# Reordering of the second routing's gate, place and dispatch steps, of the Silu work, and of the first group's final combine

A Trainium2 kernel in raw Bass, reviewed for correctness before it was run.

## The reference

~~~python
import numpy as np
import jax
import jax.numpy as jnp
def _softmax(x, axis=-1):
    return jax.nn.softmax(x, axis=axis)
def _gelu(x):
    return jax.nn.gelu(x, approximate=True)
def _silu(x):
    return jax.nn.silu(x)
def _sigmoid(x):
    return jax.nn.sigmoid(x)
def _layernorm(x, axis=-1, eps=1e-05):
    m = jnp.mean(x, axis=axis, keepdims=True)
    v = jnp.var(x, axis=axis, keepdims=True)
    return (x - m) / jnp.sqrt(v + eps)
def _scatter_add(tgt, idx, src, axis=0):
    return tgt.at[idx].add(src)
def _segment_sum(src, seg, n):
    return jax.ops.segment_sum(src, seg, n)
kernel_name = 'mk_decoder_preln_d1_seqx_r8_f31f26'
def setup_inputs(seed: int=0):
    np.random.seed(seed)
    _w = jnp.asarray
    def _rec_inputs():
        import jax
        import jax.numpy as jnp
        _rk = jax.random.key(seed)
        x = -0.0003929 + 0.9999 * jax.random.normal(jax.random.fold_in(_rk, 1), (16, 128, 128), jnp.float32)
        _lenS = 128 - jax.random.randint(jax.random.fold_in(_rk, 7), (16,), 0, max(1, 128 // 4) + 1, jnp.int32)
        _lenS2 = 128 - jax.random.randint(jax.random.fold_in(_rk, 8), (16,), 0, max(1, 128 // 4) + 1, jnp.int32)
        _ctx_512P = jax.random.normal(jax.random.fold_in(_rk, 11), (16, 16, 64), jnp.float32)
        _ctx_512c = jax.random.dirichlet(jax.random.fold_in(_rk, 511), 0.3 * jnp.ones((16,), jnp.float32), (16, 128))
        _ctx_512t = jnp.einsum('bsk,bkd->bsd', _ctx_512c, _ctx_512P)
        _ctx_512t = _ctx_512t * jax.lax.rsqrt(jnp.mean(jnp.square(_ctx_512t)) + 1e-12) * 0.953939
        ctx_512 = 4.13588e-05 + 0.999923 * (_ctx_512t + 0.3 * jax.random.normal(jax.random.fold_in(_rk, 611), (16, 128, 64), jnp.float32))
        return (x, ctx_512)
    x, ctx_512 = _rec_inputs()
    def _L0_attn_setup():
        import jax, jax.numpy as jnp
        import numpy as np
        D_MODEL, STATE, N_EXP, VOCAB = (128, 16, 4, 4000)
        B, L = (4, 256)
        EPS = 1e-05
        key = jax.random.key(seed)
        ks = jax.random.split(key, 20)
        d, s, e, f = (D_MODEL, STATE, N_EXP, 4 * D_MODEL)
        sc = 0.02
        inp = {'x': jax.random.normal(ks[0], (B, L, d), jnp.float32), 'A_log': jnp.log(jax.random.uniform(ks[1], (d, s)) * 0.9 + 0.1), 'D_param': jnp.ones((d,), jnp.float32), 'Wd': jax.random.normal(ks[2], (d, d)) * sc, 'bd': jnp.zeros((d,)), 'WB': jax.random.normal(ks[3], (d, s)) * sc, 'bB': jnp.zeros((s,)), 'WC': jax.random.normal(ks[4], (d, s)) * sc, 'bC': jnp.zeros((s,)), 'Wr': jax.random.normal(ks[5], (d, e)) * sc, 'br': jnp.zeros((e,)), 'up_w': jax.random.normal(ks[6], (e, d, f)) * sc, 'up_b': jnp.zeros((e, f)), 'down_w': jax.random.normal(ks[7], (e, f, d)) * sc, 'down_b': jnp.zeros((e, d)), 'ln_w': jnp.ones((d,)), 'ln_b': jnp.zeros((d,))}
        return inp
    _L0_attn_all = _L0_attn_setup()
    _L0_attn_in = {k: v for k, v in _L0_attn_all.items() if k in ('A_log', 'D_param', 'Wd', 'bd', 'WB', 'bB', 'WC', 'bC', 'Wr', 'br', 'up_w', 'up_b', 'down_w', 'down_b', 'ln_w', 'ln_b')}
    del _L0_attn_all
    def _L0_xattn_setup():
        import jax, jax.numpy as jnp
        import numpy as np
        B, LQ, LK = (8, 256, 256)
        QD, KD, VD = (128, 64, 64)
        key = jax.random.key(seed)
        ks = jax.random.split(key, 9)
        s = 0.02
        return {'query': jax.random.normal(ks[0], (B, LQ, QD), jnp.float32), 'key': jax.random.normal(ks[1], (B, LK, KD), jnp.float32), 'value': jax.random.normal(ks[2], (B, LK, VD), jnp.float32), 'Wq': jax.random.normal(ks[3], (QD, QD), jnp.float32) * s, 'bq': jnp.zeros((QD,), jnp.float32), 'Wk': jax.random.normal(ks[4], (KD, QD), jnp.float32) * s, 'bk': jnp.zeros((QD,), jnp.float32), 'Wv': jax.random.normal(ks[5], (VD, QD), jnp.float32) * s, 'bv': jnp.zeros((QD,), jnp.float32)}
    _L0_xattn_all = _L0_xattn_setup()
    _L0_xattn_in = {k: v for k, v in _L0_xattn_all.items() if k in ('Wq', 'bq', 'Wk', 'bk', 'Wv', 'bv')}
    del _L0_xattn_all
    def _L0_ffn_setup():
        import jax, jax.numpy as jnp
        import numpy as np
        TOP_K = 2
        CAP_FACTOR = 1.25
        EPS = 1.1920929e-07
        key = jax.random.key(seed)
        ks = jax.random.split(key, 6)
        B, S, D, E, H = (8, 256, 128, 8, 512)
        return {'hidden_states': jax.random.normal(ks[0], (B, S, D), jnp.float32), 'wg': jax.random.normal(ks[1], (D, E), jnp.float32) * 0.02, 'fc1_w': jax.random.normal(ks[2], (E, H, D), jnp.float32) * 0.02, 'fc1_b': jnp.zeros((E, H), jnp.float32), 'fc2_w': jax.random.normal(ks[3], (E, H, D), jnp.float32) * 0.02, 'fc2_b': jnp.zeros((E, D), jnp.float32), 'ln_gamma': jnp.ones((D,), jnp.float32), 'ln_beta': jnp.zeros((D,), jnp.float32)}
    _L0_ffn_all = _L0_ffn_setup()
    _L0_ffn_in = {k: v for k, v in _L0_ffn_all.items() if k in ('wg', 'fc1_w', 'fc1_b', 'fc2_w', 'fc2_b', 'ln_gamma', 'ln_beta')}
    del _L0_ffn_all
    return {'x': x, 'ctx_512': ctx_512, 'L0_attn_A_log': _L0_attn_in['A_log'], 'L0_attn_D_param': _L0_attn_in['D_param'], 'L0_attn_Wd': _L0_attn_in['Wd'], 'L0_attn_bd': _L0_attn_in['bd'], 'L0_attn_WB': _L0_attn_in['WB'], 'L0_attn_bB': _L0_attn_in['bB'], 'L0_attn_WC': _L0_attn_in['WC'], 'L0_attn_bC': _L0_attn_in['bC'], 'L0_attn_Wr': _L0_attn_in['Wr'], 'L0_attn_br': _L0_attn_in['br'], 'L0_attn_up_w': _L0_attn_in['up_w'], 'L0_attn_up_b': _L0_attn_in['up_b'], 'L0_attn_down_w': _L0_attn_in['down_w'], 'L0_attn_down_b': _L0_attn_in['down_b'], 'L0_attn_ln_w': _L0_attn_in['ln_w'], 'L0_attn_ln_b': _L0_attn_in['ln_b'], 'L0_xattn_Wq': _L0_xattn_in['Wq'], 'L0_xattn_bq': _L0_xattn_in['bq'], 'L0_xattn_Wk': _L0_xattn_in['Wk'], 'L0_xattn_bk': _L0_xattn_in['bk'], 'L0_xattn_Wv': _L0_xattn_in['Wv'], 'L0_xattn_bv': _L0_xattn_in['bv'], 'L0_ffn_wg': _L0_ffn_in['wg'], 'L0_ffn_fc1_w': _L0_ffn_in['fc1_w'], 'L0_ffn_fc1_b': _L0_ffn_in['fc1_b'], 'L0_ffn_fc2_w': _L0_ffn_in['fc2_w'], 'L0_ffn_fc2_b': _L0_ffn_in['fc2_b'], 'L0_ffn_ln_gamma': _L0_ffn_in['ln_gamma'], 'L0_ffn_ln_beta': _L0_ffn_in['ln_beta']}
def reference(x, ctx_512, L0_attn_A_log, L0_attn_D_param, L0_attn_Wd, L0_attn_bd, L0_attn_WB, L0_attn_bB, L0_attn_WC, L0_attn_bC, L0_attn_Wr, L0_attn_br, L0_attn_up_w, L0_attn_up_b, L0_attn_down_w, L0_attn_down_b, L0_attn_ln_w, L0_attn_ln_b, L0_xattn_Wq, L0_xattn_bq, L0_xattn_Wk, L0_xattn_bk, L0_xattn_Wv, L0_xattn_bv, L0_ffn_wg, L0_ffn_fc1_w, L0_ffn_fc1_b, L0_ffn_fc2_w, L0_ffn_fc2_b, L0_ffn_ln_gamma, L0_ffn_ln_beta):
    import jax
    import jax.numpy as jnp
    def _L0_attn_ref(x, A_log, D_param, Wd, bd, WB, bB, WC, bC, Wr, br, up_w, up_b, down_w, down_b, ln_w, ln_b):
        import jax, jax.numpy as jnp
        import numpy as np
        D_MODEL, STATE, N_EXP, VOCAB = (128, 16, 4, 4000)
        B, L = (4, 256)
        EPS = 1e-05
        Bb, Ll, d = x.shape
        delta = jax.nn.softplus(jnp.einsum('bld,de->ble', x, Wd) + bd)
        Bm = jnp.einsum('bld,ds->bls', x, WB) + bB
        Cm = jnp.einsum('bld,ds->bls', x, WC) + bC
        A = -jnp.exp(A_log)
        def step(h, inps):
            x_t, d_t, B_t, C_t = inps
            bar_A = jnp.exp(jnp.minimum(d_t[:, :, None] * A, 2.0))
            bar_B = jnp.clip(d_t[:, :, None] * B_t[:, None, :], -2.0, 2.0)
            h = jnp.clip(bar_A * h + bar_B * x_t[:, :, None], -100.0, 100.0)
            y = jnp.sum(h * C_t[:, None, :], axis=-1) + x_t * D_param
            return (h, y)
        h0 = jnp.zeros((Bb, d, STATE), x.dtype)
        xs = (jnp.swapaxes(x, 0, 1), jnp.swapaxes(delta, 0, 1), jnp.swapaxes(Bm, 0, 1), jnp.swapaxes(Cm, 0, 1))
        _, ys = jax.lax.scan(step, h0, xs)
        ssm_out = jnp.swapaxes(ys, 0, 1)
        flat = ssm_out.reshape(-1, d)
        routing = jax.nn.softmax(flat @ Wr + br, axis=1)
        top1_w = jnp.max(routing, axis=1)
        top1_i = jnp.argmax(routing, axis=1)
        hid = jax.nn.silu(jnp.einsum('nd,edf->enf', flat, up_w) + up_b[:, None, :])
        all_out = jnp.einsum('enf,efd->end', hid, down_w) + down_b[:, None, :]
        sel = jnp.take_along_axis(jnp.swapaxes(all_out, 0, 1), top1_i[:, None, None], axis=1)[:, 0, :]
        moe_out = (sel * top1_w[:, None]).reshape(Bb, Ll, d)
        out = ssm_out + moe_out
        mu = jnp.mean(out, axis=-1, keepdims=True)
        var = jnp.mean((out - mu) ** 2, axis=-1, keepdims=True)
        return (out - mu) * jax.lax.rsqrt(var + EPS) * ln_w + ln_b
    def _L0_xattn_ref(query, key, value, Wq, bq, Wk, bk, Wv, bv):
        import jax, jax.numpy as jnp
        import numpy as np
        B, LQ, LK = (8, 256, 256)
        QD, KD, VD = (128, 64, 64)
        q = jnp.einsum('bld,de->ble', query, Wq) + bq
        k = jnp.einsum('bld,de->ble', key, Wk) + bk
        v = jnp.einsum('bld,de->ble', value, Wv) + bv
        scores = jnp.einsum('bqe,bke->bqk', q, k)
        attn = jax.nn.softmax(scores, axis=-1)
        out = jnp.einsum('bqk,bke->bqe', attn, v)
        return out
    def _L0_ffn_ref(hidden_states, wg, fc1_w, fc1_b, fc2_w, fc2_b, ln_gamma, ln_beta):
        import jax, jax.numpy as jnp
        import numpy as np
        TOP_K = 2
        CAP_FACTOR = 1.25
        EPS = 1.1920929e-07
        B, S, D = hidden_states.shape
        E = wg.shape[1]
        N = B * S
        k = TOP_K
        C = k * int(CAP_FACTOR * ((N + E - 1) // E))
        x = hidden_states.reshape(N, D)
        scores = jax.nn.softmax(x @ wg, axis=-1)
        gates, idx = jax.lax.top_k(scores, k)
        gates = gates / jnp.clip(jnp.sum(gates, -1, keepdims=True), EPS)
        masks = jax.nn.one_hot(idx, E, dtype=jnp.int32)
        counts = masks.sum(0)
        offsets = jnp.concatenate([jnp.zeros((1, E), jnp.int32), jnp.cumsum(counts, 0)[:-1]], 0)
        loc = jnp.cumsum(masks, 0) - 1 + offsets[None]
        loc_sel = (loc * masks).sum(-1)
        keep = loc_sel < C
        gates = gates * keep.astype(gates.dtype)
        pos = jnp.where(keep, idx * C + loc_sel, E * C)
        xk = jnp.broadcast_to(x[:, None, :], (N, k, D)).reshape(N * k, D)
        buf = jnp.zeros((E * C + 1, D), x.dtype).at[pos.reshape(-1)].set(xk)
        disp = buf[:E * C].reshape(E, C, D)
        h = jax.nn.silu(jnp.einsum('ecd,ehd->ech', disp, fc1_w) + fc1_b[:, None, :])
        y = jnp.einsum('ech,ehd->ecd', h, fc2_w) + fc2_b[:, None, :]
        ybuf = jnp.concatenate([y.reshape(E * C, D), jnp.zeros((1, D), y.dtype)], 0)
        combined = jnp.sum(gates[..., None] * ybuf[pos], axis=1)
        res = hidden_states + combined.reshape(B, S, D)
        mu = jnp.mean(res, -1, keepdims=True)
        var = jnp.var(res, -1, keepdims=True)
        return (res - mu) * jax.lax.rsqrt(var + 1e-05) * ln_gamma + ln_beta
    x = x + _L0_attn_ref(_layernorm(x, axis=-1), L0_attn_A_log, L0_attn_D_param, L0_attn_Wd, L0_attn_bd, L0_attn_WB, L0_attn_bB, L0_attn_WC, L0_attn_bC, L0_attn_Wr, L0_attn_br, L0_attn_up_w, L0_attn_up_b, L0_attn_down_w, L0_attn_down_b, L0_attn_ln_w, L0_attn_ln_b)
    x = x + _L0_xattn_ref(_layernorm(x, axis=-1), ctx_512, ctx_512, L0_xattn_Wq, L0_xattn_bq, L0_xattn_Wk, L0_xattn_bk, L0_xattn_Wv, L0_xattn_bv)
    x = x + _L0_ffn_ref(_layernorm(x, axis=-1), L0_ffn_wg, L0_ffn_fc1_w, L0_ffn_fc1_b, L0_ffn_fc2_w, L0_ffn_fc2_b, L0_ffn_ln_gamma, L0_ffn_ln_beta)
    return x
_drawn_inputs = setup_inputs
def setup_inputs(seed=0):
    import zlib
    import numpy as np
    out = dict(_drawn_inputs(seed))
    spreads = {'L0_attn_D_param': (1.0, 0.2),
     'L0_attn_bd': (0.0, 0.8),
     'L0_attn_bB': (0.0, 0.1),
     'L0_attn_bC': (0.0, 0.1),
     'L0_attn_br': (0.0, 0.573),
     'L0_attn_up_b': (0.0, 0.8),
     'L0_attn_down_b': (0.0, 0.472),
     'L0_attn_ln_w': (1.0, 0.2),
     'L0_attn_ln_b': (0.0, 0.1),
     'L0_xattn_bq': (0.0, 0.8),
     'L0_xattn_bk': (0.0, 0.8),
     'L0_xattn_bv': (0.0, 0.1),
     'L0_ffn_fc1_b': (0.0, 0.8),
     'L0_ffn_fc2_b': (0.0, 0.351),
     'L0_ffn_ln_gamma': (1.0, 0.2),
     'L0_ffn_ln_beta': (0.0, 0.1)}
    factors = {'L0_attn_Wr': 3.909,
     'L0_attn_up_w': 6.103,
     'L0_attn_down_w': 5.659,
     'L0_xattn_Wq': 7.942,
     'L0_xattn_Wk': 7.441,
     'L0_ffn_fc1_w': 4.603,
     'L0_ffn_fc2_w': 4.184}
    for name, (base, spread) in spreads.items():
        noise = np.random.default_rng([zlib.crc32(name.encode()), seed]).standard_normal(out[name].shape)
        drawn = base * np.exp(spread * noise) if base else spread * noise
        out[name] = jnp.asarray(drawn.astype(out[name].dtype))
    for name, factor in factors.items():
        out[name] = (out[name] * factor).astype(out[name].dtype)
    return out
~~~

## The kernel before

This version passed the check below.

Parts that the change does not touch are left out, as marked.

~~~python
from contextlib import ExitStack
import concourse.bass as bass
from concourse import mybir
ALU = mybir.AluOpType
ACT = mybir.ActivationFunctionType
AX = mybir.AxisListType
F32 = mybir.dt.float32
BF16 = mybir.dt.bfloat16
U32 = mybir.dt.uint32
I32 = mybir.dt.int32
P = 128
TILES = 16
GT = 4
G = TILES // GT
GW = GT * P
TOKENS = TILES * P
NS = 16
UNITS = G * NS
CTXD = 64
E1 = 4
E2 = 8
FT = 4
HID = FT * P
NROW = 2 * NS + 1
CAP = 2 * int(1.25 * ((TOKENS + E2 - 1) // E2))
CT = CAP // P
SLOTS = E2 * CAP
HALF = CAP // 2
QN = SLOTS // GW
ROW = P + 1
NOWHERE = 0x7F000000
EPS = 1e-5
GATE_EPS = 1.1920929e-07
CLIP_DB = 2.0
CLIP_H = 100.0
LOW = -3.0e38
C_UPB, C_FCB, C_BD, C_D, C_BQ, C_BK = 0, 16, 48, 49, 50, 51
NVEC = 52
A_RING, A_BATCH, HC_RING = 8, 4, 3
PRE0 = -NS
def pre_at(k, step):
    g, r = divmod(k - PRE0 - step, NS)
    return g if r == 0 and 0 <= g < G else None
def mix_at(k, step):
    g, r = divmod(k - NS - 1 - step, NS)
    return g if r == 0 and 0 <= g < G else None
KV_SLOTS = [[NS * (g + 1) + r for r in (10, 14, 15)] for g in range(G - 2)]
# ... lines 48 to 51 left out
LATE_STEPS = {0: 0, 1: 0, 2: 1, 3: 1, 4: 2, 5: 3, 6: 4, 7: 5, 9: 6, 10: 6, 11: 7, 12: 8, 13: 9, 14: 10, 15: 11,
              16: 12, 17: 13, 18: 13, 19: 14, 20: 15, 21: 16}
LATE_PLACES = 20
# ... lines 55 to 62 left out
FC_SLOT = 7
FIRST_SLOT = PRE0
LAST_SLOT = NS * G + 22 + LATE_STEPS[21]
def decoder_layer(nc, x, ctx, A_log, D_param, Wd, bd, WB, bB, WC, bC, Wr, br, up_w, up_b, down_w,
                  down_b, ln_w, ln_b, Wq, bq, Wk, bk, Wv, bv, wg, fc1_w, fc1_b, fc2_w, fc2_b,
                  ln_gamma, ln_beta, out):
    with ExitStack() as st:
        def sb(name, shape, dt=F32):
            return st.enter_context(nc.sbuf_tensor(name, shape, dt))
        def sem(name):
            return st.enter_context(nc.semaphore(name))
# ... lines 74 to 116 left out
        slots_in = nc.dram_tensor("slots_in", [SLOTS, ROW], F32)
        y_rows = nc.dram_tensor("y_rows", [2 * TOKENS, P], F32)
# ... lines 119 to 177 left out
        bank = [st.enter_context(nc.psum_tensor(f"bank{i}", [P, GW], F32)) for i in range(8)]
        B_BANK, C_BANK, MIX_BANK, DOWN_BANK, PRE_BANK, ATT_BANK = 0, 1, 2, 5, 6, 7
        UP_BANKS = (3, 4)
# ... lines 181 to 217 left out
        N_CONST = 13
        at = {}
        def grp(t, g):
            return t[:, g * GW:(g + 1) * GW]
        def gsl(g):
            return slice(g * GT, (g + 1) * GT)
        def count_bank(g):
# ... lines 225 to 228 left out
        def _(v):
# ... lines 230 to 234 left out
            def link(ins):
                v.wait_ge(dve_done, do(ins))
            def ln_stats(src, g, k):
                for j in range(GT):
                    do(v.bn_stats(stats[:, g * GT + j, :], src[:, g * GT + j, :]))
# ... lines 240 to 244 left out
                at["vpe", k, g] = n[0]
            def ln_apply(dst, src, g, k):
                v.wait_ge(rstd_done[k], g + 1)
                v.wait_ge(dve_done, at["vpe", k, g])
# ... lines 249 to 364 left out
            def rank(g, k):
# ... lines 366 to 374 left out
                do(v.tensor_tensor(dif[:, k, sl, 8:10], mx[:, k, sl, 0:2], top.to_broadcast([P, GT, 2]),
                                   ALU.subtract))
                at["dif", k, g] = n[0]
                v.wait_ge(dve_done, n[0])
                do(v.tensor_copy(ixf[:, k, sl, 0:2], ix[:, k, sl, 0:2]))
                at["ixf", k, g] = n[0]
            def one_hot(dst, g, k, r):
                return v.tensor_tensor(dst, ixf[:, k, gsl(g), r:r + 1].to_broadcast([P, GT, 8]),
                                       iota8[:].unsqueeze(1).to_broadcast([P, GT, 8]), ALU.is_equal)
            def route_first(g):
                v.wait_ge(lg_ps[0], g + 1)
                v.wait_ge(ld_w2, 16 * N_W2)
                do(v.tensor_tensor(lg[:, 0, gsl(g), 0:E1],
                                   bank[MIX_BANK][:, 0:GT * E1].rearrange("p (i e) -> p i e", e=E1),
                                   br_b[:].unsqueeze(1).to_broadcast([P, GT, E1]), ALU.add))
                at["lg", 0, g] = n[0]
                rank(g, 0)
            def inverse_sum(g, k):
                sl = gsl(g)
                v.wait_ge(ex_done[k], g + 1)
                v.wait_ge(dve_done, at["ixf", k, g])
                link(v.tensor_reduce(zs[:, k, sl], ex[:, k, sl, 0:8], AX.X, ALU.add))
                link(v.reciprocal(rz[:, k, sl], zs[:, k, sl]))
            def gate_first(g):
                sl = gsl(g)
                inverse_sum(g, 0)
                link(one_hot(gate[:, sl, :], g, 0, 0))
                do(v.tensor_tensor(gate[:, sl, :], gate[:, sl, :],
                                   rz[:, 0, sl].unsqueeze(2).to_broadcast([P, GT, 8]), ALU.mult))
                at["gate", g] = n[0]
            def add_expert(g, e):
                v.wait_ge(dn_ps, (g * E1 + e + 1) * GT)
                v.wait_ge(init_done, g + 1)
                v.wait_ge(dve_done, at["acc", g, e - 1] if e else at["gate", g])
                for j in range(GT):
                    i = g * GT + j
                    do(v.scalar_tensor_tensor(acc[:, i, :], bank[DOWN_BANK][:, j * P:(j + 1) * P],
                                              gate[:, i, e:e + 1], acc[:, i, :], ALU.mult, ALU.add))
                at["acc", g, e] = n[0]
            def row_max(g):
                v.wait_ge(sc_ps, g + 1)
                do(v.tensor_reduce(nmx[:, gsl(g)], tiles3(bank[ATT_BANK][:]), AX.X, ALU.max, negate=True))
                at["nmx", g] = n[0]
            def add_attention(g):
                v.wait_ge(p_done, g + 1)
                link(v.reciprocal(rps[:, gsl(g)], psums[:, gsl(g)]))
                v.wait_ge(o_ps, g + 1)
                v.wait_ge(biased[4], g + 1)
                for j in range(GT):
                    i = g * GT + j
                    do(v.scalar_tensor_tensor(x_tok[:, i, :], bank[ATT_BANK][:, j * P:(j + 1) * P],
                                              rps[:, i:i + 1], x_tok[:, i, :], ALU.mult, ALU.add))
                at["x2", g] = n[0]
                v.wait_ge(dve_done, n[0])
            def number_tokens(g):
                do(v.tensor_copy(xrow[:, gsl(g), P:P + 1].bitcast(I32), token[:, gsl(g)].unsqueeze(2)))
                at["row", g] = n[0]
            def route_second(g):
                v.wait_ge(lg_ps[1], g + 1)
                do(v.tensor_copy(lg[:, 1, gsl(g), :],
                                 bank[ATT_BANK][:, 0:GT * E2].rearrange("p (i e) -> p i e", e=E2)))
                at["lg", 1, g] = n[0]
                rank(g, 1)
            def gate_second(g):
                sl = gsl(g)
                inverse_sum(g, 1)
                link(v.tensor_tensor(g2[:, sl, :], ex[:, 1, sl, 8:10],
                                     rz[:, 1, sl].unsqueeze(2).to_broadcast([P, GT, 2]), ALU.mult))
                link(v.tensor_tensor(den[:, sl], g2[:, sl, 0], g2[:, sl, 1], ALU.add))
                link(v.tensor_scalar_max(den[:, sl], den[:, sl], GATE_EPS))
                link(v.reciprocal(den[:, sl], den[:, sl]))
                do(v.tensor_tensor(g2[:, sl, :], g2[:, sl, :], den[:, sl].unsqueeze(2).to_broadcast([P, GT, 2]),
                                   ALU.mult))
                for r in range(2):
                    link(one_hot(oh[:, r, sl, :], g, 1, r))
                do(v.tensor_copy(oh_bf[:, :, sl, :], oh[:, :, sl, :]))
                at["oh", g] = n[0]
            def places(g):
                sl = gsl(g)
                v.wait_ge(cum_ps, g + 1)
                cum = bank[count_bank(g)][:, 0:2 * GT * 8].rearrange("p (r i e) -> p r i e", r=2, i=GT)
                tot = bank[count_bank(g)][:, 2 * GT * 8:4 * GT * 8].rearrange("p (r i e) -> p r i e", r=2, i=GT)
                for j in range(GT):
                    i = g * GT + j
                    link(v.tensor_tensor(off[:, i + 1, :, :], off[:, i, :, :], tot[:, :, j, :], ALU.add))
                link(v.tensor_scalar_add(loc[:, :, sl, :], cum, -1.0))
                at["cum", g] = n[0]
                for r in range(2):
                    do(v.tensor_tensor(loc[:, r, sl, :], loc[:, r, sl, :], off[:, sl, r, :], ALU.add))
                v.wait_ge(dve_done, n[0])
                choose(sl)
                at["pos", g] = n[0]
            def keep_second(sl, seen):
                first = off[:, seen:seen + 1, 0, :].to_broadcast([P, sl.stop - sl.start, 8])
                link(v.tensor_tensor(ahead[:, sl, :], oh[:, 1, sl, :], first, ALU.mult))
                link(v.tensor_reduce(aheads[:, sl], ahead[:, sl, :], AX.X, ALU.add))
                link(v.tensor_tensor(aheads[:, sl], aheads[:, sl], locs[:, 1, sl], ALU.add))
                link(v.tensor_scalar(keep[:, 1, sl], aheads[:, sl], CAP - 0.5, None, ALU.is_lt))
            def choose(sl):
                for r in range(2):
                    do(v.tensor_tensor(loc[:, r, sl, :], loc[:, r, sl, :], oh[:, r, sl, :], ALU.mult))
                v.wait_ge(dve_done, n[0])
                for r in range(2):
                    do(v.tensor_reduce(locs[:, r, sl], loc[:, r, sl, :], AX.X, ALU.add))
                v.wait_ge(dve_done, n[0])
                do(v.tensor_scalar(keep[:, 0, sl], locs[:, 0, sl], CAP - 0.5, None, ALU.is_lt))
                keep_second(sl, sl.stop)
                do(v.scalar_tensor_tensor(pos[:, 0, sl], ixf[:, 1, sl, 0], float(CAP), locs[:, 0, sl],
                                          ALU.mult, ALU.add))
                link(v.scalar_tensor_tensor(pos[:, 1, sl], ixf[:, 1, sl, 1], float(CAP), locs[:, 1, sl],
                                            ALU.mult, ALU.subtract))
                link(v.tensor_scalar_add(pos[:, 1, sl], pos[:, 1, sl], float(CAP - 1)))
                link(v.scalar_tensor_tensor(pos[:, :, sl], pos[:, :, sl], -float(SLOTS), keep[:, :, sl],
                                            ALU.add, ALU.mult))
                link(v.tensor_scalar_add(posu[:, :, sl], pos[:, :, sl], float(SLOTS)))
            def around(k):
                for e in range(E1):
                    if (g := mix_at(k, 4 * e + 9)) is not None:
                        add_expert(g, e)
                if (g := pre_at(k, 0)) is not None:
                    v.wait_ge(ld_x[g], 16)
                    ln_stats(x_tok, g, 0)
                if (g := pre_at(k, 1)) is not None:
                    ln_apply(xn, x_tok, g, 0)
                    if g == 0:
                        decays()
                if (g := pre_at(k, 4)) is not None:
                    split_rows(g)
                if (g := pre_at(k, 12)) is not None:
                    bound_drive(g)
                if (g := pre_at(k, 13)) is not None:
                    bound_state(g)
                if (g := pre_at(k, 15)) is not None:
                    decide(g)
                if (g := mix_at(k, 1)) is not None:
                    route_first(g)
                if (g := mix_at(k, 4)) is not None:
                    gate_first(g)
                if (g := att_at(k, 0)) is not None:
                    v.wait_ge(dve_done, at["acc", g, E1 - 1])
                    ln_stats(acc, g, 1)
                if (g := att_at(k, 1)) is not None:
                    ln_center(g, 0)
# ... lines 518 to 521 left out
                if (g := att_at(k, 3)) is not None:
                    ln_stats(x_tok, g, 2)
                if (g := att_at(k, 4)) is not None:
                    ln_apply(xn, x_tok, g, 2)
                if (g := att_at(k, 9)) is not None:
                    row_max(g)
                if (g := att_at(k, 13)) is not None:
                    add_attention(g)
                    ln_stats(x_tok, g, 3)
                if (g := att_at(k, 14)) is not None:
                    ln_apply(xn, x_tok, g, 3)
                    number_tokens(g)
                if (g := att_at(k, 17)) is not None:
                    route_second(g)
                if (g := att_at(k, 19)) is not None:
                    gate_second(g)
                if (g := att_at(k, 21)) is not None:
                    places(g)
            def slot(k, clipped=False):
                if 0 <= k + 1 < UNITS and k >= 0:
                    drive(k + 1)
                if 0 <= k < UNITS:
                    scan(k, clipped)
                if 1 <= k <= UNITS:
                    read_out(k - 1)
                around(k)
            link(v.memset(lg[:], LOW))
            link(v.memset(off[:, 0, :, :], 0.0))
            for k in range(FIRST_SLOT, 0):
                slot(k)
            drive(0)
            for g in range(G):
                flag = v.value_load(flags[0:1, g:g + 1], min_val=0, max_val=1)
                before = n[0]
# ... lines 556 to 562 left out
            for k in range(UNITS, LAST_SLOT + 1):
                slot(k)
            keep_second(slice(0, TILES), TILES)
            for r in range(2):
                link(v.tensor_tensor(g2[:, :, r], g2[:, :, r], keep[:, r, :], ALU.mult))
            at["gates"] = n[0]
            def destinations(e):
                v.wait_ge(ld_xe[e % 2], 16 * (e // 2 + 1))
                link(v.tensor_scalar(second[:], slot_no[:], off[:, TILES, 0, e:e + 1], float(TOKENS),
                                     ALU.is_ge, ALU.mult))
                link(v.tensor_tensor(dest[:, e, :], xe_tok[:, e % 2, :, P].bitcast(I32), second[:], ALU.add))
                at["dest", e] = n[0]
            def take_out(t):
                q = t // GT
                v.wait_ge(dn2_ps, t + 1)
                if t % GT == 0 and q >= 2:
                    v.wait_ge(y_sent[q % 2], 16 * GT * (q // 2))
                do(v.tensor_tensor(yslot[:, q % 2, t % GT * P:(t % GT + 1) * P], bank[4 + t % 2][:, 0:P],
                                   fb_b[:, t // CT, :], ALU.add))
                at["yslot", t] = n[0]
            v.wait_ge(ld_fb, 16)
            for e in range(E2 + 1):
                if e < E2:
                    destinations(e)
                if e:
                    for t in range(CT * (e - 1), CT * e):
                        take_out(t)
            for g in range(G):
                v.wait_ge(acc_done, g + 1)
                for r, src in enumerate((first_y, second_y)):
                    v.wait_ge(weighted, GT * (2 * g + r + 1))
                    link(v.tensor_tensor(acc[:, gsl(g), :], acc[:, gsl(g), :], src[:, gsl(g), :], ALU.add))
                ln_stats(acc, g, 4)
                ln_center(g, 2)
                at["centered", g] = n[0]
            v.wait_ge(biased[3], G)
            v.wait_ge(rstd_done[4], G)
            ln_scale_add(acc, G - 1)
            at["out"] = n[0]
        @block.sync
        def _(sp):
            def load(dst, src, done):
                sp.dma_start(dst, src).then_inc(done, 16)
            def everywhere(t, k):
                return t.rearrange("(o d) -> o d", o=1).broadcast_to([P, k])
            load(x_tok[:, gsl(0), :], x[gsl(0)].rearrange("b t d -> t b d"), ld_x[0])
            for dst, src in ((wd_sb[:], Wd), (Alog_sb[:], A_log), (wbc_sb[:, 0:NS], WB), (wbc_sb[:, NS:2 * NS], WC),
                             (bbc_b[:, 0:NS], everywhere(bB, NS)), (bbc_b[:, NS:2 * NS], everywhere(bC, NS))):
                load(dst, src, ld_w)
            for k, t in enumerate((ln_w, ln_b, ln_gamma, ln_beta, bv)):
                load(affine[:, k, :], everywhere(t, P), ld_affine)
            load(x_tok[:, gsl(1), :], x[gsl(1)].rearrange("b t d -> t b d"), ld_x[1])
            load(fc1raw, fc1_w.rearrange("e (t p) d -> p e t d", p=P), ld_fc)
            load(w1[:], up_w.rearrange("e d f -> d e f"), ld_moe1)
            load(w2[:], down_w.rearrange("e (t p) d -> p e t d", p=P), ld_moe1)
            sp.wait_ge(const_done, N_CONST)
            load(bias1[0:E1, :], down_b, ld_moe1)
            load(wr_sb[:], Wr, ld_w2)
            load(br_b[:], everywhere(br, E1), ld_w2)
            load(wq_sb[:], Wq, ld_w2)
            load(wk_sb[:], Wk, ld_w2)
# ... lines 624 to 626 left out
            for g in range(2, G):
                load(x_tok[:, gsl(g), :], x[gsl(g)].rearrange("b t d -> t b d"), ld_x[g])
            load(fc2[:], fc2_w.rearrange("e (t p) d -> p e t d", p=P), ld_fc)
            for q in range(QN):
                load(slots_in[q * GW:(q + 1) * GW, :].rearrange("(p r) d -> p r d", p=P), blank, zeroed)
            for q in range(2 * G):
                load(y_rows[q * GW:(q + 1) * GW, :].rearrange("(p r) d -> p r d", p=P), blank[:, :, 0:P], zeroed)
            sp.wait_ge(up_ps, G * E1 * FT)
            sp.dma_start(fb_b, fc2_b.rearrange("(o e) d -> o e d", o=1).broadcast_to([P, E2, P])).then_inc(ld_fb, 16)
            sp.wait_ge(scattered, 16 * 2 * TILES)
            for e in range(E2):
                if e >= 2:
                    sp.wait_ge(xeT_ps, e - 1)
                    sp.wait_ge(dve_done, at["dest", e - 2])
                sp.dma_start(xe_tok[:, e % 2, :, :], slots_in[e * CAP:(e + 1) * CAP, :].rearrange(
                    "(j p) d -> p j d", p=P)).then_inc(ld_xe[e % 2], 16)
            for k in range(2):
                sp.wait_ge(y_sent[k], 16 * GT * (QN // 2))
            for g in range(G):
                for r, dst in enumerate((first_y, second_y)):
                    sp.dma_start(dst[:, gsl(g), :], y_rows[r * TOKENS + g * GW:r * TOKENS + (g + 1) * GW, :]
                                 .rearrange("(j p) d -> p j d", p=P)).then_inc(ld_y[g], 16)
            for g in range(G):
                if g < G - 1:
                    sp.wait_ge(fin_done, 2 * (g + 1))
                else:
                    sp.wait_ge(dve_done, at["out"])
                sp.dma_start(out[gsl(g)].rearrange("b t d -> t b d"), acc[:, gsl(g), :]).then_inc(stored, 16)
            sp.wait_ge(stored, 16 * G)
        @block.gpsimd
        def _(pool):
# ... lines 658 to 693 left out
            def add_bias(g, w):
                pool.tensor_tensor(x_tok[:, gsl(g), :], x_tok[:, gsl(g), :],
                                   affine[:, w, :].unsqueeze(1).to_broadcast([P, GT, P]), ALU.add
                                   ).then_inc(biased[w], 1)
            def inverse_root(g, k):
                pool.wait_ge(dve_done, at["vpe", k, g])
                pool.tensor_tensor(rstd[:, gsl(g)], vpe[:, gsl(g)], nhalf[:], ALU.pow).then_inc(rstd_done[k], 1)
            def dispatch(r, i):
                pool.indirect_dma_start(slots_in[:], bass.IndirectOffsetOnAxis(ap=posu[:, r, i:i + 1], axis=0),
                                        xrow[:, i, :], None, bounds_check=SLOTS - 1,
                                        oob_is_err=False).then_inc(scattered, 16)
            def add_state(k):
                g = k // NS
                if k % NS == 0:
                    pool.wait_ge(y_started, g + 1)
                else:
                    pool.wait_ge(summed, k)
                pool.wait_ge(dve_done, at["hc", k])
                pool.tensor_tensor(grp(yD, g), grp(yD, g), hc[:, k % HC_RING, :], ALU.add).then_inc(summed, 1)
            for k in range(FIRST_SLOT, LAST_SLOT + 1):
                if 0 <= k - 1 < UNITS:
# ... lines 715 to 721 left out
                if (g := pre_at(k, 7)) is not None:
                    pool.wait_ge(sp_ln, g + 1)
                    pool.wait_ge(relu_done, g + 1)
                    pool.tensor_tensor(grp(delta, g), grp(delta, g), z1[:], ALU.add).then_inc(delta_done, 1)
                if (g := pre_at(k, 8)) is not None:
                    pool.wait_ge(delta_done, g + 1)
                    pool.wait_ge(xT_done[0], g + 1)
                    pool.tensor_tensor(grp(u, g), grp(delta, g), grp(xT, g), ALU.mult).then_inc(u_done, 1)
                if (g := pre_at(k, 12)) is not None:
                    pool.wait_ge(dve_done, at["boundmax", g])
                    pool.wait_ge(absx_done, g + 1)
                    pool.tensor_tensor(z2[:], z2[:], absx[:], ALU.mult).then_inc(w_done, 1)
                if (g := att_at(k, 0)) is not None:
                    inverse_root(g, 1)
                if (g := att_at(k, 3)) is not None:
                    inverse_root(g, 2)
                if (g := att_at(k, 5)) is not None:
                    pool.wait_ge(dve_done, at["norm", 2, g])
                    add_bias(g, 4)
                if (g := att_at(k, 13)) is not None:
                    inverse_root(g, 3)
                if (g := att_at(k, 14)) is not None:
                    pool.wait_ge(dve_done, at["norm", 3, g])
                    pool.tensor_copy(acc[:, gsl(g), :], xn[:, gsl(g), :]).then_inc(acc_done, 1)
                    pool.wait_ge(biased[4], g + 1)
                    add_bias(g, 3)
                if (g := att_at(k, 21)) is not None:
                    if g == 0:
                        pool.wait_ge(zeroed, 16 * (QN + 2 * G))
                    pool.wait_ge(dve_done, at["pos", g])
                    if g:
                        pool.wait_ge(scattered, 16 * 2 * GT * g)
                    for r in range(2):
                        for j in range(GT):
                            dispatch(r, g * GT + j)
            for q in range(QN):
                for j in range(GT):
                    t = q * GT + j
                    pool.wait_ge(dve_done, at["yslot", t])
                    pool.wait_ge(dve_done, at["dest", t // CT])
                    pool.indirect_dma_start(
                        y_rows[:], bass.IndirectOffsetOnAxis(ap=dest[:, t // CT, t % CT:t % CT + 1], axis=0),
                        yslot[:, q % 2, j * P:(j + 1) * P], None, bounds_check=2 * TOKENS - 1,
                        oob_is_err=False).then_inc(y_sent[q % 2], 16)
            for g in range(G):
                inverse_root(g, 4)
                if g < G - 1:
                    pool.wait_ge(dve_done, at["centered", g])
                    pool.wait_ge(rstd_done[4], g + 1)
                    pool.tensor_tensor(acc[:, gsl(g), :], acc[:, gsl(g), :],
                                       rstd[:, gsl(g)].unsqueeze(2).to_broadcast([P, GT, P]), ALU.mult
                                       ).then_inc(fin_done, 1)
                    pool.wait_ge(fin_done, 2 * g + 1)
                    pool.tensor_tensor(acc[:, gsl(g), :], acc[:, gsl(g), :], x_tok[:, gsl(g), :], ALU.add
                                       ).then_inc(fin_done, 1)
        @block.scalar
        def _(act):
            def load(dst, src, done):
                act.dma_start(dst, src).then_inc(done, 16)
            for src, r in ((bd, C_BD), (D_param, C_D), (bq, C_BQ), (bk, C_BK)):
                load(vecs[r:r + 1, :], src.rearrange("(o d) -> o d", o=1), ld_vec)
            load(vecs[C_UPB:C_UPB + E1 * FT, :], up_b.rearrange("e (t p) -> (e t) p", p=P), ld_vec)
            load(vecs[C_FCB:C_FCB + E2 * FT, :], fc1_b.rearrange("e (t p) -> (e t) p", p=P), ld_vec)
            act.wait_ge(ld_w, 16 * N_W)
            act.activation(Alog_sb[:], Alog_sb[:], ACT.Exp).then_inc(A_exp, 1)
# ... lines 787 to 798 left out
                    act.wait_ge(dve_done, at["h", k - A_RING])
                act.activation(a[:, k % A_RING, :, 1:P], tiles3(grp(delta, g))[:, :, 1:P], ACT.Exp,
                               scale=A_sb[:, s:s + 1]).then_inc(a_done, 1)
            def exp_scores(g, k):
                act.wait_ge(dve_done, at["dif", k, g])
                act.activation(ex[:, k, gsl(g), :], dif[:, k, gsl(g), :], ACT.Exp).then_inc(ex_done[k], 1)
            def silu(g, i):
                e, f = i // FT, i % FT
                m = g * E1 + e
                act.wait_ge(up_ps, m * FT + f + 1)
                if f == 0 and m >= 2:
                    act.wait_ge(dn_ps, GT * (m - 1))
                act.activation(hid[:, m % 2, f, :], bank[UP_BANKS[f % 2]][:], ACT.Silu,
                               bias=cols[:, C_UPB + i:C_UPB + i + 1]).then_inc(hid_done, 1)
            for k in range(FIRST_SLOT, LAST_SLOT + 1):
                for i in range(E1 * FT):
                    if (g := mix_at(k, i)) is not None:
                        silu(g, i)
                if (g := pre_at(k, 4)) is not None:
                    act.wait_ge(sp_exp, 2 * g + 1)
                    act.activation(z0[:], z0[:], ACT.Exp, scale=-1.0).then_inc(sp_exp, 1)
                if (g := mix_at(k, 3)) is not None:
                    exp_scores(g, 0)
                if (g := pre_at(k, 12)) is not None:
                    if g:
                        act.wait_ge(dve_done, at["hbound", g - 1])
                    act.wait_ge(delta_done, g + 1)
                    act.activation(am[:, :, 1:P], tiles3(grp(delta, g))[:, :, 1:P], ACT.Exp,
                                   scale=A_sb[:, NS:NS + 1]).then_inc(amax_done, 1)
                if (g := att_at(k, 10)) is not None:
                    act.wait_ge(dve_done, at["nmx", g])
                    for j in range(GT):
                        i = g * GT + j
                        act.activation(xn[:, i, :], bank[ATT_BANK][:, j * P:(j + 1) * P], ACT.Exp,
                                       bias=nmx[:, i:i + 1], accum_out=psums[:, i:i + 1]
                                       ).then_inc(p_done if j == GT - 1 else p_step, 1)
                if (g := att_at(k, 18)) is not None:
                    exp_scores(g, 1)
# ... lines 837 to 868 left out
                if 0 <= (e := k - FC_SLOT) < E2:
                    act.wait_ge(fcT_ps, e + 1)
                    act.activation(fc1T[:, e, :], bank[ATT_BANK][:], ACT.Copy).then_inc(fcT_done, 1)
                if (g := mix_at(k, 6)) is not None:
                    act.wait_ge(gT_ps, g + 1)
                    act.activation(gT[:], bank[MIX_BANK][0:8, :], ACT.Copy).then_inc(gT_done, 1)
                if (g := mix_at(k, 8)) is not None:
                    act.wait_ge(init_ps, g + 1)
                    act.activation(acc[:, gsl(g), :], tiles3(bank[MIX_BANK][:]), ACT.Copy).then_inc(init_done, 1)
                if (g := kv_at(k, 0)) is not None:
                    act.wait_ge(ctxT_ps, g + 1)
# ... lines 880 to 885 left out
                                   bias=cols[:, C_BK:C_BK + 1]).then_inc(k_done, 1)
                if (g := kv_at(k, 2)) is not None:
                    act.wait_ge(v_ps, g + 1)
                    act.activation(values(g), tiles3(bank[MIX_BANK][:]), ACT.Copy).then_inc(v_done, 1)
                if (g := att_at(k, 5)) is not None:
                    turn(1, g, ATT_BANK)
                if (g := att_at(k, 6)) is not None:
                    act.wait_ge(q_ps, g + 1)
                    act.activation(grp(yD, g), bank[ATT_BANK][:], ACT.Identity,
                                   bias=cols[:, C_BQ:C_BQ + 1]).then_inc(q_done, 1)
                if (g := att_at(k, 11)) is not None:
                    act.wait_ge(pT_ps, g + 1)
                    act.activation(grp(xT, g), bank[ATT_BANK][:], ACT.Copy).then_inc(pT_done, 1)
                if (g := att_at(k, 15)) is not None:
                    turn(2, g, ATT_BANK)
            def copy_expert(e):
                act.wait_ge(xeT_ps, e + 1)
                if e >= 2:
                    act.wait_ge(up2_ps, 2 * FT * (e - 1))
                act.activation(xeT[:, e % 2, 0:GW], bank[6][:], ACT.Copy).then_inc(xeT_done, 1)
                act.activation(xeT[:, e % 2, GW:CAP], bank[7][:, 0:CAP - GW], ACT.Copy).then_inc(xeT_done, 1)
            copy_expert(0)
            for e in range(E2):
                for k in range(2 * FT):
                    hf, f = k // FT, k % FT
                    m = e * 2 * FT + k
                    act.wait_ge(up2_ps, m + 1)
                    if k == 0 and e >= 2:
                        act.wait_ge(dn2_ps, CT * (e - 1))
                    act.activation(hid2[:, e % 2, f, hf * HALF:(hf + 1) * HALF], bank[m % 4][:, 0:HALF],
                                   ACT.Silu, bias=cols[:, C_FCB + e * FT + f:C_FCB + e * FT + f + 1]
                                   ).then_inc(hid2_done, 1)
                if e + 1 < E2:
                    copy_expert(e + 1)
            act.wait_ge(dve_done, at["gates"])
            for g in range(G):
                act.wait_ge(ld_y[g], 32)
                for r, t in enumerate((first_y, second_y)):
                    for i in range(g * GT, (g + 1) * GT):
                        act.activation(t[:, i, :], t[:, i, :], ACT.Copy, scale=g2[:, i, r:r + 1]
                                       ).then_inc(weighted, 1)
        @block.tensor
        def _(pe):
            pe.wait_ge(const_done, N_CONST)
            pe.wait_ge(ld_vec, 16 * N_VEC)
            pe.transpose(bank[ATT_BANK][:, 0:NVEC], vecs[:], ident[0:NVEC, 0:NVEC]).then_inc(cols_ps, 1)
            read = {MIX_BANK: None, PRE_BANK: None, ATT_BANK: (cols_done, 1)}
            def claim(b, reader):
                if read[b]:
                    pe.wait_ge(*read[b])
                read[b] = reader
                return bank[b]
            def turn_xn(k, g, b):
                o = claim(b, (xT_done[k], g + 1))
# ... lines 940 to 951 left out
            def broadcast_row(b, row, g, done):
                pe.wait_ge(rows_done, g + 1)
                pe.matmul(bank[b][:], selid[:, row:row + 1].to_broadcast([3 * NROW, P]), rows[:, g % 2, :],
                          start=True, stop=True).then_inc(done, 1)
            def up(g, i):
                e, f = i // FT, i % FT
                m = (g * E1 + e) * FT + f
                if m >= 2:
                    pe.wait_ge(hid_done, m - 1)
                pe.matmul(bank[UP_BANKS[f % 2]][:], w1[:, e, f * P:(f + 1) * P], grp(yD, g),
                          start=True, stop=True).then_inc(up_ps, 1)
            def down(g, e, j):
                m = g * E1 + e
                pe.wait_ge(hid_done, (m + 1) * FT)
                if j == 0 and m:
                    pe.wait_ge(dve_done, at["acc", (m - 1) // E1, (m - 1) % E1])
                for f in range(FT):
                    ins = pe.matmul(bank[DOWN_BANK][:, j * P:(j + 1) * P], hid[:, m % 2, f, j * P:(j + 1) * P],
                                    w2[:, e, f, :], start=(f == 0), stop=(f == FT - 1))
                ins.then_inc(dn_ps, 1)
            def around(k):
# ... lines 973 to 1052 left out
            def around_attention(k):
# ... lines 1054 to 1103 left out
                if (g := att_at(k, 20)) is not None:
                    o = claim(count_bank(g), (dve_done, at["cum", g]))
                    pe.wait_ge(dve_done, at["oh", g])
                    nc_ = 2 * GT * 8
                    pe.matmul(o[:, 0:nc_], tri[:], oh_bf[:, :, gsl(g), :], start=True, stop=True)
# ... lines 1109 to 1145 left out
            def expert_down(e):
                pe.wait_ge(hid2_done, 2 * FT * (e + 1))
                for j in range(CT):
                    t = e * CT + j
# ... lines 1150 to 1164 left out
_INS = ['x', 'ctx_512', 'L0_attn_A_log', 'L0_attn_D_param', 'L0_attn_Wd', 'L0_attn_bd', 'L0_attn_WB',
# ... lines 1166 to 1170 left out
def kernel(**inputs):
# ... lines 1172 to 1177 left out
    for name in _INS:
        arr = _np.ascontiguousarray(inputs[name])
        arrays[f"in_{name}_dram"] = arr
        args.append(nc.dram_tensor(f"in_{name}_dram", arr.shape, _mybir.dt.from_np(arr.dtype),
                                   kind="ExternalInput").ap())
    args.append(nc.dram_tensor("out_0_dram", (TILES, P, P), F32, kind="ExternalOutput").ap())
# ... lines 1184 to 1187 left out
~~~

## The change

The change shortens the critical path into and out of the second mixture of experts. One-hot choices are made first so that counting can start, places are computed and released to the scatter one choice at a time, and the gate weights are computed afterwards. ScalarE's Silu work moves to the end of each slot, behind the work that other engines wait for. In the final combine, VectorE weights and adds the first group's first-choice rows itself as soon as they land, so ScalarE starts with the second-choice rows.

~~~diff
--- before.py
+++ after.py
@@ -434,22 +434,26 @@
                 do(v.tensor_copy(lg[:, 1, gsl(g), :],
                                  bank[ATT_BANK][:, 0:GT * E2].rearrange("p (i e) -> p i e", e=E2)))
                 at["lg", 1, g] = n[0]
                 rank(g, 1)
+            def choices(g):
+                sl = gsl(g)
+                v.wait_ge(dve_done, at["ixf", 1, g])
+                for r in range(2):
+                    do(one_hot(oh[:, r, sl, :], g, 1, r))
+                v.wait_ge(dve_done, n[0])
+                do(v.tensor_copy(oh_bf[:, :, sl, :], oh[:, :, sl, :]))
+                at["oh", g] = n[0]
             def gate_second(g):
                 sl = gsl(g)
                 inverse_sum(g, 1)
                 link(v.tensor_tensor(g2[:, sl, :], ex[:, 1, sl, 8:10],
                                      rz[:, 1, sl].unsqueeze(2).to_broadcast([P, GT, 2]), ALU.mult))
                 link(v.tensor_tensor(den[:, sl], g2[:, sl, 0], g2[:, sl, 1], ALU.add))
                 link(v.tensor_scalar_max(den[:, sl], den[:, sl], GATE_EPS))
                 link(v.reciprocal(den[:, sl], den[:, sl]))
-                do(v.tensor_tensor(g2[:, sl, :], g2[:, sl, :], den[:, sl].unsqueeze(2).to_broadcast([P, GT, 2]),
-                                   ALU.mult))
-                for r in range(2):
-                    link(one_hot(oh[:, r, sl, :], g, 1, r))
-                do(v.tensor_copy(oh_bf[:, :, sl, :], oh[:, :, sl, :]))
-                at["oh", g] = n[0]
+                link(v.tensor_tensor(g2[:, sl, :], g2[:, sl, :], den[:, sl].unsqueeze(2).to_broadcast([P, GT, 2]),
+                                     ALU.mult))
             def places(g):
                 sl = gsl(g)
                 v.wait_ge(cum_ps, g + 1)
                 cum = bank[count_bank(g)][:, 0:2 * GT * 8].rearrange("p (r i e) -> p r i e", r=2, i=GT)
@@ -461,33 +465,33 @@
                 at["cum", g] = n[0]
                 for r in range(2):
                     do(v.tensor_tensor(loc[:, r, sl, :], loc[:, r, sl, :], off[:, sl, r, :], ALU.add))
                 v.wait_ge(dve_done, n[0])
-                choose(sl)
-                at["pos", g] = n[0]
+                for r in range(2):
+                    choose(g, r)
             def keep_second(sl, seen):
                 first = off[:, seen:seen + 1, 0, :].to_broadcast([P, sl.stop - sl.start, 8])
                 link(v.tensor_tensor(ahead[:, sl, :], oh[:, 1, sl, :], first, ALU.mult))
                 link(v.tensor_reduce(aheads[:, sl], ahead[:, sl, :], AX.X, ALU.add))
                 link(v.tensor_tensor(aheads[:, sl], aheads[:, sl], locs[:, 1, sl], ALU.add))
                 link(v.tensor_scalar(keep[:, 1, sl], aheads[:, sl], CAP - 0.5, None, ALU.is_lt))
-            def choose(sl):
-                for r in range(2):
-                    do(v.tensor_tensor(loc[:, r, sl, :], loc[:, r, sl, :], oh[:, r, sl, :], ALU.mult))
-                v.wait_ge(dve_done, n[0])
-                for r in range(2):
-                    do(v.tensor_reduce(locs[:, r, sl], loc[:, r, sl, :], AX.X, ALU.add))
-                v.wait_ge(dve_done, n[0])
-                do(v.tensor_scalar(keep[:, 0, sl], locs[:, 0, sl], CAP - 0.5, None, ALU.is_lt))
-                keep_second(sl, sl.stop)
-                do(v.scalar_tensor_tensor(pos[:, 0, sl], ixf[:, 1, sl, 0], float(CAP), locs[:, 0, sl],
-                                          ALU.mult, ALU.add))
-                link(v.scalar_tensor_tensor(pos[:, 1, sl], ixf[:, 1, sl, 1], float(CAP), locs[:, 1, sl],
-                                            ALU.mult, ALU.subtract))
-                link(v.tensor_scalar_add(pos[:, 1, sl], pos[:, 1, sl], float(CAP - 1)))
-                link(v.scalar_tensor_tensor(pos[:, :, sl], pos[:, :, sl], -float(SLOTS), keep[:, :, sl],
+            def choose(g, r):
+                sl = gsl(g)
+                link(v.tensor_tensor(loc[:, r, sl, :], loc[:, r, sl, :], oh[:, r, sl, :], ALU.mult))
+                link(v.tensor_reduce(locs[:, r, sl], loc[:, r, sl, :], AX.X, ALU.add))
+                if r == 0:
+                    do(v.tensor_scalar(keep[:, 0, sl], locs[:, 0, sl], CAP - 0.5, None, ALU.is_lt))
+                    link(v.scalar_tensor_tensor(pos[:, 0, sl], ixf[:, 1, sl, 0], float(CAP), locs[:, 0, sl],
+                                                ALU.mult, ALU.add))
+                else:
+                    keep_second(sl, sl.stop)
+                    link(v.scalar_tensor_tensor(pos[:, 1, sl], ixf[:, 1, sl, 1], float(CAP), locs[:, 1, sl],
+                                                ALU.mult, ALU.subtract))
+                    link(v.tensor_scalar_add(pos[:, 1, sl], pos[:, 1, sl], float(CAP - 1)))
+                link(v.scalar_tensor_tensor(pos[:, r, sl], pos[:, r, sl], -float(SLOTS), keep[:, r, sl],
                                             ALU.add, ALU.mult))
-                link(v.tensor_scalar_add(posu[:, :, sl], pos[:, :, sl], float(SLOTS)))
+                link(v.tensor_scalar_add(posu[:, r, sl], pos[:, r, sl], float(SLOTS)))
+                at["pos", r, g] = n[0]
             def around(k):
                 for e in range(E1):
                     if (g := mix_at(k, 4 * e + 9)) is not None:
                         add_expert(g, e)
@@ -533,11 +537,12 @@
                     number_tokens(g)
                 if (g := att_at(k, 17)) is not None:
                     route_second(g)
                 if (g := att_at(k, 19)) is not None:
-                    gate_second(g)
+                    choices(g)
                 if (g := att_at(k, 21)) is not None:
                     places(g)
+                    gate_second(g)
             def slot(k, clipped=False):
                 if 0 <= k + 1 < UNITS and k >= 0:
                     drive(k + 1)
                 if 0 <= k < UNITS:
@@ -588,11 +593,18 @@
                     for t in range(CT * (e - 1), CT * e):
                         take_out(t)
             for g in range(G):
                 v.wait_ge(acc_done, g + 1)
+                if g == 0:
+                    v.wait_ge(ld_y[0], 16)
+                    for i in range(GT):
+                        do(v.scalar_tensor_tensor(acc[:, i, :], first_y[:, i, :], g2[:, i, 0:1], acc[:, i, :],
+                                                  ALU.mult, ALU.add))
+                    v.wait_ge(dve_done, n[0])
                 for r, src in enumerate((first_y, second_y)):
-                    v.wait_ge(weighted, GT * (2 * g + r + 1))
-                    link(v.tensor_tensor(acc[:, gsl(g), :], acc[:, gsl(g), :], src[:, gsl(g), :], ALU.add))
+                    if g or r:
+                        v.wait_ge(weighted, GT * (2 * g + r))
+                        link(v.tensor_tensor(acc[:, gsl(g), :], acc[:, gsl(g), :], src[:, gsl(g), :], ALU.add))
                 ln_stats(acc, g, 4)
                 ln_center(g, 2)
                 at["centered", g] = n[0]
             v.wait_ge(biased[3], G)
@@ -747,12 +759,12 @@
                     add_bias(g, 3)
                 if (g := att_at(k, 21)) is not None:
                     if g == 0:
                         pool.wait_ge(zeroed, 16 * (QN + 2 * G))
-                    pool.wait_ge(dve_done, at["pos", g])
                     if g:
                         pool.wait_ge(scattered, 16 * 2 * GT * g)
                     for r in range(2):
+                        pool.wait_ge(dve_done, at["pos", r, g])
                         for j in range(GT):
                             dispatch(r, g * GT + j)
             for q in range(QN):
                 for j in range(GT):
@@ -810,11 +822,8 @@
                     act.wait_ge(dn_ps, GT * (m - 1))
                 act.activation(hid[:, m % 2, f, :], bank[UP_BANKS[f % 2]][:], ACT.Silu,
                                bias=cols[:, C_UPB + i:C_UPB + i + 1]).then_inc(hid_done, 1)
             for k in range(FIRST_SLOT, LAST_SLOT + 1):
-                for i in range(E1 * FT):
-                    if (g := mix_at(k, i)) is not None:
-                        silu(g, i)
                 if (g := pre_at(k, 4)) is not None:
                     act.wait_ge(sp_exp, 2 * g + 1)
                     act.activation(z0[:], z0[:], ACT.Exp, scale=-1.0).then_inc(sp_exp, 1)
                 if (g := mix_at(k, 3)) is not None:
@@ -897,8 +906,11 @@
                     act.wait_ge(pT_ps, g + 1)
                     act.activation(grp(xT, g), bank[ATT_BANK][:], ACT.Copy).then_inc(pT_done, 1)
                 if (g := att_at(k, 15)) is not None:
                     turn(2, g, ATT_BANK)
+                for i in range(E1 * FT):
+                    if (g := mix_at(k, i)) is not None:
+                        silu(g, i)
             def copy_expert(e):
                 act.wait_ge(xeT_ps, e + 1)
                 if e >= 2:
                     act.wait_ge(up2_ps, 2 * FT * (e - 1))
@@ -920,9 +932,9 @@
             act.wait_ge(dve_done, at["gates"])
             for g in range(G):
                 act.wait_ge(ld_y[g], 32)
                 for r, t in enumerate((first_y, second_y)):
-                    for i in range(g * GT, (g + 1) * GT):
+                    for i in range(g * GT, (g + 1) * GT) if g or r else ():
                         act.activation(t[:, i, :], t[:, i, :], ACT.Copy, scale=g2[:, i, r:r + 1]
                                        ).then_inc(weighted, 1)
         @block.tensor
         def _(pe):
~~~

## The check

The check is the build for the chip, then a run in the instruction-level simulator with its race detector on. The run must end, and the outputs must be finite and agree with the reference within bounds. The ways it can end:

A. it passes
B. a data race: two accesses to the same memory (SBUF, PSUM or DRAM) that nothing orders, a PSUM bank conflict among them
C. a semaphore race: a wait that different increments can meet, or an increment or clear that is not ordered with a wait and can change what the wait sees
D. deadlock or hang: instructions wait on each other for ever, whether the build finds the cycle, the simulator stops, or the run times out
E. NaN or inf turns up in an output or on the way
F. wrong values: finite, but they differ from the reference by more than the check allows
G. a read of memory that was never written or still holds another tile's data, or an access out of bounds
H. the build refuses the kernel: no space, an operand or instruction that the hardware rules do not allow, or a check of the builder such as low-precision accumulation
I. the chip stops the program with an error

## The review, before the run

**Final combine, group 0 (highest risk).** VectorE now runs `v.wait_ge(ld_y[0], 16)` and then reads `first_y[:, i, :]`. The writer is the sync engine's loop `for r, dst in enumerate((first_y, second_y))`, where both transfers end in `.then_inc(ld_y[g], 16)`. For g = 0 that is two DMAs, 32 increments in total, on one semaphore.

Nothing stands between the two `sp.dma_start` calls, so both are in flight together. The value 16 can come from the `first_y` load, from the `second_y` load, or from a mixture such as 10 + 6. The Trainium skill's DMA page says that completion is not FIFO per issuing engine. It also says that a lower threshold on a semaphore shared by two in-flight DMAs can pass before the first has landed.

The old reader was safe because `act.wait_ge(ld_y[g], 32)` needs every increment. Other shared semaphores in the shown code are waited on at a full total, or have their phases separated: `ld_xe[e % 2]`, `y_sent[q % 2]`, `scattered`. The new wait has neither protection. The second increment is also unordered with VectorE's wait. A separate semaphore for `first_y` of group 0, or a wait for 32, would close it.

**`weighted` counts.** ScalarE skips g = 0, r = 0, so the totals are 4 after (0,1), 8 after (1,0) and 12 after (1,1). VectorE waits `GT * (2 * g + r)`, which gives 4, 8 and 12. These agree. ScalarE does not touch group 0 of `first_y`, so the new read has no conflict with an in-place scaling.

**`acc` and `g2` in the combine.** `acc` is ordered by `acc_done`. `g2` is linked before `at["gates"]`. The four new accumulations are followed by `v.wait_ge(dve_done, n[0])` before the next add.

**`choices` and counting.** `choices` waits for `at["ixf", 1, g]`, writes both one-hots, waits, then copies to `oh_bf`. PE waits for `at["oh", g]` before the count matmul. Slices are per group, so nothing in flight is overwritten.

**`places` and `choose`.** Both offset additions are waited for before `choose`. For r = 0, `keep` is issued with `do`, and the following `link` waits on a count that covers both it and `pos`. For r = 1, `keep_second` is linked throughout and reads `off[:, sl.stop]`, already written. The place formulas are unchanged.

**Dispatch.** Pool waits `at["pos", r, g]` before the four scatters of choice r. VectorE may write `posu[:, 1, sl]` while scatters read `posu[:, 0, i:i+1]`, but those are different bytes. `xrow` numbering is earlier in VectorE's order. The `zeroed` and `scattered` waits remain.

**`gate_second` after `places`.** It still waits for `ex_done[1]`. Its last multiply is now linked, so the closing multiply by `keep` sees finished gates. `at["cum", g]` comes earlier, which only helps the bank claim.

**Silu at the end of ScalarE's slot.** A cycle would need ScalarE work in slot k to depend on a Silu of the same slot. `up` waits `hid_done >= m - 1`, a Silu two back. VectorE's `add_expert` is at mix step 4e+9, while that expert's last Silu is at 4e+3. This leaves room for the downs in later slots. PE's slot order is partly hidden, so a small deadlock chance remains.

**Shapes and numerics.** The new `scalar_tensor_tensor` operands are fp32 [128, 128] in SBUF with a [128, 1] scalar, all from partition 0. The multiply-add differs from the old path by rounding at most.

The place that deserves the least trust is `v.wait_ge(ld_y[0], 16)`. A detector could instead report the unordered read of `first_y`, but the ambiguous wait is the direct fault.

A 0.11, B 0.09, C 0.71, D 0.05, E 0.005, F 0.01, G 0.01, H 0.01, I 0.005

Forecast: C

## The result

The version failed with a semaphore race.

~~~text
SemaphoreRace: DVE (I-6298) waits for semaphore $193 ld_y0 >= 16, which can be met by SP (I-6476) (incremented it to 16) and also by SP (I-6477) (incremented it to 32): on hardware the wait may pass after either.
~~~

## The repair

A later version passed the same check. Against the failing version:

~~~diff
--- before.py
+++ after.py
@@ -589,19 +589,19 @@
             for e in range(E2 + 1):
                 if e < E2:
                     destinations(e)
                 if e:
                     for t in range(CT * (e - 1), CT * e):
                         take_out(t)
             for g in range(G):
                 v.wait_ge(acc_done, g + 1)
                 if g == 0:
-                    v.wait_ge(ld_y[0], 16)
+                    v.wait_ge(ld_y[0], 32)
                     for i in range(GT):
                         do(v.scalar_tensor_tensor(acc[:, i, :], first_y[:, i, :], g2[:, i, 0:1], acc[:, i, :],
                                                   ALU.mult, ALU.add))
                     v.wait_ge(dve_done, n[0])
                 for r, src in enumerate((first_y, second_y)):
                     if g or r:
                         v.wait_ge(weighted, GT * (2 * g + r))
                         link(v.tensor_tensor(acc[:, gsl(g), :], acc[:, gsl(g), :], src[:, gsl(g), :], ALU.add))
                 ln_stats(acc, g, 4)
~~~

## Why

The fault is one wait in VectorE's final combine: `v.wait_ge(ld_y[0], 16)`, placed before the new reads of `first_y[:, i, :]`.

The semaphore is filled by the sync engine's loop `for r, dst in enumerate((first_y, second_y))`, whose transfers end in `.then_inc(ld_y[g], 16)`. For g = 0 the loop body runs twice. The trip r = 0 loads `first_y` and the trip r = 1 loads `second_y`. Each adds 16 to `ld_y[0]`, so the final value is 32. No other increment of it appears in the printed code.

Between those two trips the sync engine executes no wait. The waits on `y_sent` stand before the whole loop, so both loads of group 0 can be in flight together.

The wait for 16 is meant to say that `first_y` has landed. It says only that 16 increments have arrived. If the first load delivers all its increments before the second delivers any, the first brings the count to 16. Otherwise increments of the second load can bring the count to 16, alone or mixed with some of the first's, while `first_y` is still moving.

The tool reports this pair: `ld_y0 >= 16` can be met by one SP instruction that `incremented it to 16` and also by another that `incremented it to 32`. These match the two loads counted above, which are the only incrementers shown. Before the change the only reader shown was ScalarE, with `act.wait_ge(ld_y[g], 32)`, which needs both loads. The same line is still correct in the failing version.

The repair changes that one number: `v.wait_ge(ld_y[0], 32)`. The value 32 is the full total for group 0. It is reached only when both loads have delivered everything, and nothing shown adds to it later. No smaller set of the increments can meet the wait, so the order in which the loads finish no longer matters. This cures the fault: `first_y` has landed whenever the wait passes.

The rest of the change is identical in the failing and the passing version, so it had no part in this failure. That covers `choices`, `places`, `choose`, the split `at["pos", r, g]`, the later `gate_second`, the Silu loop at the end of ScalarE's slot and the new `weighted` counts 4, 8, 12 and so on to 28.

The repair has a price that can be read from the code. VectorE now also waits for `second_y`, so it no longer starts as soon as the first rows land. Giving `first_y` of group 0 its own semaphore would keep the early start, but ScalarE's wait for 32 on `ld_y[0]` would then have to become 16, or it would never be met. That repair was not run.

The evidence does not settle how much time either form costs. It also does not settle whether the simulator's numbers would have been wrong in the failing version, since the report is about the wait and no output comparison is shown.

## On a chip

Yes, it could do harm on a chip: VectorE could weight stale bytes of `first_y` into `acc`, giving wrong outputs for group 0 with no error raised. The Trainium skill's DMA page supports this: completion counts come from engines that finish independently, and two in-flight DMAs sharing a semaphore were observed on trn2 to leave 1 to 8 partitions stale behind a partial-total wait. No chip run of this kernel is shown.

## The review in hindsight

The review was right about both the line and the letter. The deciding step was to go from `v.wait_ge(ld_y[0], 16)` to every writer of that semaphore. It counted two DMAs and 32 increments for g = 0, and noted that "Nothing stands between the two `sp.dma_start` calls".

It then compared the new wait with the old reader's `act.wait_ge(ld_y[g], 32)`, and with other shared semaphores that are waited on at a full total or have separated phases. This explains why only the new wait is ambiguous. Its second proposed remedy, "a wait for 32", is the repair that passed.

It also separated the ambiguous wait from the unordered read of `first_y` that follows from it, and put the direct fault under C. Its check of the `weighted` counts is consistent with the repaired version passing with those lines unchanged.

## What to carry to other kernels

When a change adds an earlier reader to a semaphore that several DMAs raise, list every increment that can be in flight at that moment. Where no wait stands between the DMAs, a wait below the count that all of them reach together does not name any one of them, even if the DMAs are issued in order from one engine. Wait for that full count, or give the transfer that must be recognised alone its own semaphore and recount every other wait on the old one.
